# A change to a kernel

A Trainium2 kernel in Tile. Each change is traced through the code before it is run; then its result is given, and at the end why.

## The inputs

From the reference program:

~~~python
kernel_name = 'mk_sandwich_d1_jaxref_r4_343e3b'
_drawn_inputs = setup_inputs
def setup_inputs(seed: int=0):
    np.random.seed(seed)
    _w = jnp.asarray
    def _L0_attn_setup():
        import jax, jax.numpy as jnp
        import numpy as np
        H = 16
        G = 4
        THETA = 10000.0
        def _rope(x, cos, sin):
            x0 = x[..., ::2]
            x1 = x[..., 1::2]
            r0 = x0 * cos - x1 * sin
            r1 = x0 * sin + x1 * cos
            return jnp.stack([r0, r1], axis=-1).reshape(x.shape)
        key = jax.random.key(seed)
        ks = jax.random.split(key, 5)
        B, S, D = (2, 512, 256)
        return {'x': jax.random.normal(ks[0], (B, S, D), jnp.float32), 'Wq': jax.random.normal(ks[1], (D, D), jnp.float32) * 0.02, 'Wk': jax.random.normal(ks[2], (D, D // G), jnp.float32) * 0.02, 'Wv': jax.random.normal(ks[3], (D, D // G), jnp.float32) * 0.02, 'Wo': jax.random.normal(ks[4], (D, D), jnp.float32) * 0.02}
    _L0_attn_in = _L0_attn_setup()
    def _L0_ffn_setup():
        import jax, jax.numpy as jnp
        import numpy as np
        THRESH_FACTOR = 0.7
        def ternary_quantize(w):
            delta = THRESH_FACTOR * jnp.mean(jnp.abs(w))
            return jnp.where(w > delta, 1.0, jnp.where(w < -delta, -1.0, 0.0)).astype(w.dtype)
        key = jax.random.key(seed)
        k1, k2, k3 = jax.random.split(key, 3)
        B, S, D_IN, D_OUT = (8, 1024, 256, 256)
        inp = {'input': jax.random.normal(k1, (B, S, D_IN), dtype=jnp.float32), 'weight': jax.random.normal(k2, (D_OUT, D_IN), dtype=jnp.float32) * (1.0 / np.sqrt(D_IN)), 'alpha': jnp.ones((1,), dtype=jnp.float32), 'bias': jax.random.normal(k3, (D_OUT,), dtype=jnp.float32) * (1.0 / np.sqrt(D_IN))}
        return inp
    _L0_ffn_in = _L0_ffn_setup()
    _d = {'L0_attn_x': _L0_attn_in['x'], 'L0_attn_Wq': _L0_attn_in['Wq'], 'L0_attn_Wk': _L0_attn_in['Wk'], 'L0_attn_Wv': _L0_attn_in['Wv'], 'L0_attn_Wo': _L0_attn_in['Wo'], 'L0_ffn_weight': _L0_ffn_in['weight'], 'L0_ffn_alpha': _L0_ffn_in['alpha'], 'L0_ffn_bias': _L0_ffn_in['bias']}
    _x0 = _d['L0_attn_x']
    _d['L0_attn_x'] = jax.random.normal(jax.random.fold_in(jax.random.key(seed), 1), (8, 1024, 256), dtype=_x0.dtype)
    del _x0
    return _d
def setup_inputs(seed=0):
    import zlib
    import numpy as np
    out = dict(_drawn_inputs(seed))
    spreads = {}
    factors = {'L0_attn_Wq': 3.738, 'L0_attn_Wk': 3.697, 'L0_ffn_bias': 8.0}
    for name, (base, spread) in spreads.items():
        noise = np.random.default_rng([zlib.crc32(name.encode()), seed]).standard_normal(out[name].shape)
        drawn = base * np.exp(spread * noise) if base else spread * noise
        out[name] = jnp.asarray(drawn.astype(out[name].dtype))
    for name, factor in factors.items():
        out[name] = (out[name] * factor).astype(out[name].dtype)
    return out
~~~

## The kernel

This version passes the check below.

~~~python
from contextlib import ExitStack
import concourse.bass as bass
import concourse.tile as tile
from concourse import mybir
from concourse.masks import make_identity
from concourse._compat import with_exitstack
F32 = mybir.dt.float32
F32R = mybir.dt.float32r
AF = mybir.ActivationFunctionType
ALU = mybir.AluOpType
AX = mybir.AxisListType
PSUM = bass.MemoryType.PSUM
DRAM = bass.MemoryType.DRAM
P = 128
H = 16
HKV = 4
G = H // HKV
HD = 16
UT = 4
UQ = UT * P
EPS = 1e-5
THRESH_FACTOR = 0.7
@with_exitstack
def kernel_body(
    ctx: ExitStack,
    tc: tile.TileContext,
    x: bass.AP,
    w_q: bass.AP,
    w_k: bass.AP,
    w_v: bass.AP,
    w_o: bass.AP,
    ffn_w: bass.AP,
    alpha: bass.AP,
    bias: bass.AP,
    cos: bass.AP,
    sin: bass.AP,
    out: bass.AP,
):
    nc = tc.nc
    B, S, D = x.shape
    DK = HKV * HD
    ROT = D + DK
    QKV = ROT + DK
    ND = D // P
    NK = S // P
    UPB = S // UQ
    NU = B * UPB
    NROW = 3 * HD
    const = ctx.enter_context(tc.tile_pool(name="const", bufs=1))
    xp = ctx.enter_context(tc.tile_pool(name="xp", bufs=2))
    small = ctx.enter_context(tc.tile_pool(name="small", bufs=4))
    work = ctx.enter_context(tc.tile_pool(name="work", bufs=2))
    qkp = ctx.enter_context(tc.tile_pool(name="qkp", bufs=1))
    ep = ctx.enter_context(tc.tile_pool(name="ep", bufs=4))
    avp = ctx.enter_context(tc.tile_pool(name="avp", bufs=5))
    tailp = ctx.enter_context(tc.tile_pool(name="tailp", bufs=1))
    dram = ctx.enter_context(tc.tile_pool(name="dram", bufs=3, space=DRAM))
    ps_mx = ctx.enter_context(tc.tile_pool(name="ps_mx", bufs=2, space=PSUM))
    ps_e = ctx.enter_context(tc.tile_pool(name="ps_e", bufs=3, space=PSUM))
    ps_av = ctx.enter_context(tc.tile_pool(name="ps_av", bufs=1, space=PSUM))
    def load_x(u, tag, bufs):
        b, half = divmod(u, UPB)
        t = xp.tile([P, UT, D], F32, tag=tag, name=f"{tag}_{u}", bufs=bufs)
        nc.sync.dma_start(
            out=t, in_=x[b, half * UQ : (half + 1) * UQ, :].rearrange("(t p) d -> p t d", p=P)
        )
        return t
    x_sb = {0: load_x(0, "x", 2)}
    ident = const.tile([P, P], F32, name="ident")
    make_identity(nc, ident)
    mhalf = const.tile([P, 2], F32, name="mhalf")
    nc.gpsimd.memset(mhalf, -0.5)
    fill = const.tile([32, 2, P], F32, name="fill")
    for i, value in enumerate((0.0, -1.0)):
        nc.gpsimd.memset(fill[:, i, :], value)
    ident_r = const.tile([P, P], F32R, name="ident_r")
    nc.vector.tensor_copy(ident_r, ident)
    wqkv = tailp.tile([P, ND, QKV], F32, tag="hl0", name="wqkv")
    for src, lo, n in ((w_q, 0, D), (w_k, D, DK), (w_v, ROT, DK)):
        nc.scalar.dma_start(
            out=wqkv[:, :, lo : lo + n], in_=src.rearrange("(c p) n -> p c n", p=P)
        )
    cos_sb = const.tile([P, NK, ROT // 2], F32, name="cos_sb")
    sin_sb = const.tile([P, NK, ROT], F32, name="sin_sb")
    fill_d = dram.tile([2, 32 * P], F32, tag="fill", name="fill_d", bufs=1)
    for half in range(UPB):
        ts = slice(half * UT, (half + 1) * UT)
        nc.sync.dma_start(out=cos_sb[:, ts, :], in_=cos[:, ts, :])
        nc.sync.dma_start(out=sin_sb[:, ts, :], in_=sin[:, ts, :])
        if half == 0:
            nc.scalar.dma_start(out=fill_d.rearrange("i (p c) -> p i c", p=32), in_=fill)
            x_sb[1] = load_x(1, "x", 2)
    wo = tailp.tile([P, ND, D], F32, tag="hl1", name="wo")
    nc.scalar.dma_start(out=wo, in_=w_o.rearrange("(c p) n -> p c n", p=P))
    bias_bc = const.tile([P, D], F32, name="bias_bc")
    nc.scalar.dma_start(out=bias_bc, in_=bias.partition_broadcast(P))
    alpha_bc = const.tile([P, 1], F32, name="alpha_bc")
    nc.scalar.dma_start(out=alpha_bc, in_=alpha.partition_broadcast(P))
    k_st, v_aug, q_st = [], [], []
    for i in range(2):
        q_st.append(const.tile([P, G, 2, UQ], F32R, name=f"q_st{i}"))
    for i in range(3):
        k_st.append(const.tile([P, 2, S], F32R, name=f"k_st{i}"))
        v_aug.append(const.tile([P, NK, HKV, 32], F32, name=f"v_aug{i}"))
    def fill_rows(st, value, lo, n):
        width = st.shape[1] * st.shape[2] * (st.shape[3] if len(st.shape) > 3 else 1)
        for a in range(2):
            dst = st[64 * a + lo : 64 * a + lo + n].bitcast(F32)
            nc.sync.dma_start(
                out=dst.rearrange("p j c t -> p (j c t)" if len(st.shape) > 3 else "p c t -> p (c t)"),
                in_=fill_d[value : value + 1, 0:width].to_broadcast([n, width]),
            )
    def fill_constant_parts(i):
        fill_rows(k_st[i], 1, NROW, 64 - NROW)
        nc.gpsimd.memset(v_aug[i], 1.0)
        if i < 2:
            fill_rows(q_st[i], 0, NROW, 64 - NROW)
    def split(eng, hi, lo, src):
        if eng is nc.vector:
            nc.scalar.copy(hi, src)
        else:
            eng.tensor_scalar(hi, src, 1.0, 0.0, ALU.mult, ALU.add)
        eng.tensor_tensor(lo, src, hi.bitcast(F32), ALU.subtract)
    def split_weights(w, name):
        parts = [const.tile(list(w.shape), F32R, name=name + l) for l in "hl"]
        split(nc.vector, parts[0], parts[1], w)
        return parts
    spare = [1]
    def psum(shape, name, dtype=F32):
        if spare[0]:
            spare[0] += 1
            if spare[0] % 5 < 2:
                return ps_mx.tile(shape, dtype, tag="sm", name=name)
        return ps_e.tile(shape, dtype, tag="se", name=name)
    wt = const.tile([P, ND, D], F32R, name="wt")
    def prepare_ffn_weight():
        ones = work.tile([P, P], F32, tag="qt", name="ones")
        nc.gpsimd.memset(ones, 1.0)
        fw = tailp.tile([P, ND, D], F32, tag="a0", name="fw")
        nc.scalar.dma_start(out=fw, in_=ffn_w.rearrange("(c p) d -> p c d", p=P))
        part = small.tile([P, 1], F32, tag="part", name="part")
        nc.vector.tensor_reduce(part, fw, AX.XY, ALU.add, apply_absolute_value=True)
        tot = psum([P, 1], "tot")
        nc.tensor.matmul(tot, ones, part, start=True, stop=True)
        delta = small.tile([P, 2], F32, tag="delta", name="delta")
        nc.vector.tensor_scalar(
            delta[:, 0:1], tot, 1.0 / (D * D), THRESH_FACTOR, ALU.mult, ALU.mult
        )
        nc.vector.tensor_scalar(delta[:, 1:2], delta[:, 0:1], -1.0, None, ALU.mult)
        up = tailp.tile([P, ND, D], F32, tag="a1", name="up")
        down = tailp.tile([P, ND, D], F32, tag="x10", name="down")
        nc.vector.tensor_scalar(up, fw, delta[:, 0:1], None, ALU.is_gt)
        nc.vector.tensor_scalar(down, fw, delta[:, 1:2], None, ALU.is_lt)
        nc.vector.tensor_tensor(up, up, down, ALU.subtract)
        pt = psum([P, ND, D], "pt_w")
        for oc in range(ND):
            for dc in range(ND):
                nc.tensor.transpose(
                    pt[:, dc, oc * P : (oc + 1) * P], up[:, oc, dc * P : (dc + 1) * P], ident
                )
        nc.vector.tensor_copy(wt, pt)
    def ln_stats(src):
        mv = small.tile([P, 2, 2], F32, tag="mv", name="mv")
        for t in range(2):
            st = small.tile([P, 6], F32, tag="bnst", name="bnst")
            nc.vector.bn_stats(st, src[:, t, :])
            nc.vector.bn_aggr(mv[:, t, :], st)
        sc = small.tile([P, 2], F32, tag="lnsc", name="lnsc")
        nc.gpsimd.tensor_scalar(sc, mv[:, :, 1], EPS, 1.0, ALU.add, ALU.mult)
        nc.gpsimd.tensor_tensor(sc, sc, mhalf, ALU.pow)
        return mv, sc
    def ln_apply(eng, dst, src, stats):
        mv, sc = stats
        for t in range(2):
            eng.tensor_scalar(
                dst[:, t, :], src[:, t, :], mv[:, t, 0:1], sc[:, t : t + 1], ALU.subtract, ALU.mult
            )
    def transposed(src, tag, name):
        pt = psum([P, 2, ND, P], f"pt_{name}", F32R)
        for t in range(2):
            for c in range(ND):
                nc.tensor.transpose(pt[:, t, c, :], src[:, t, c * P : (c + 1) * P], ident_r)
        dst = work.tile([P, 2, ND, P], F32R, tag=tag, name=name)
        nc.scalar.copy(dst, pt.bitcast(F32))
        return dst
    TERMS = ((0, 0), (0, 1), (1, 0))
    def product(out, xt, t, w, terms=TERMS):
        steps = [(i, j, c) for i, j in terms for c in range(ND)]
        for k, (i, j, c) in enumerate(steps):
            nc.tensor.matmul(
                out, xt[i][:, t, c, :], w[j][:, c, :], start=(k == 0), stop=(k == len(steps) - 1)
            )
    dq = {}
    class Project:
        def __init__(self, u, eng):
            self.u, self.eng = u, eng
            self.b, self.half = divmod(u, UPB)
            self.xs, self.xt = [], {}
            xn = qkp.tile([P, UT, D], F32, tag="xn", name=f"xn_{u}")
            xs = qkp.tile([P, 2, UT, D], F32R, tag="hl", name=f"xs_{u}")
            for p in range(2):
                ts = slice(2 * p, 2 * p + 2)
                stats = ln_stats(x_sb[u][:, ts, :])
                ln_apply(eng, xn[:, ts, :], x_sb[u][:, ts, :], stats)
                split(eng, xs[:, 0, ts, :], xs[:, 1, ts, :], xn[:, ts, :])
                self.xs.append(xs[:, :, ts, :])
        def x(self, p, l):
            self.xt[p, l] = transposed(self.xs[p][:, l], f"xt{l}", f"xt{l}_{self.u}_{p}")
        def p(self, t):
            u, ts, eng = self.u, self.half * UT + t, self.eng
            if t == 0:
                self.rot = qkp.tile([P, UT, ROT], F32, tag="xn", name=f"rot_{u}")
            pq = psum([P, QKV], f"pq_{u}_{t}")
            product(pq, [self.xt[t // 2, l] for l in range(2)], t % 2, wqkv_s)
            nc.scalar.copy(
                v_aug[self.b % 3][:, ts, :, 0:HD],
                pq[:, ROT:].rearrange("p (r d) -> p r d", d=HD),
            )
            qk = pq[:, :ROT]
            if eng is not nc.vector:
                qk = work.tile([P, ROT], F32, tag="qk", name=f"qk_{u}_{t}")
                nc.scalar.copy(qk, pq[:, :ROT])
            rot = self.rot[:, t, :]
            eng.tensor_tensor(
                rot.rearrange("p (i e) -> p i e", e=2),
                qk.rearrange("p (i e) -> p i e", e=2),
                cos_sb[:, ts, :].unsqueeze(2).to_broadcast([P, ROT // 2, 2]),
                ALU.mult,
            )
            t2 = work.tile([P, ROT], F32, tag="t2", name=f"t2_{u}_{t}")
            eng.tensor_tensor(t2[:, 0::2], qk[:, 1::2], sin_sb[:, ts, 0::2], ALU.mult)
            eng.tensor_tensor(t2[:, 1::2], qk[:, 0::2], sin_sb[:, ts, 1::2], ALU.mult)
            eng.tensor_tensor(rot, rot, t2, ALU.add)
        def split(self, dst, pt, name):
            if self.eng is not nc.vector:
                qt = work.tile([P, UQ], F32, tag="qt", name=name)[: pt.shape[0]]
                if len(pt.shape) == 3:
                    qt = qt.rearrange("p (c k) -> p c k", c=ND)
                nc.scalar.copy(qt, pt)
                pt = qt
            split(self.eng, dst[:, 0], dst[:, 1], pt)
        def q(self, p):
            u = self.u
            if p == 0:
                self.hl = qkp.tile([P, 2, 3, UQ], F32R, tag="hl", name=f"hl_{u}")
            pt = psum([P, ND, 2 * P], f"ptq_{u}_{p}")
            for c in range(ND):
                for t in range(2):
                    nc.tensor.transpose(
                        pt[:, c, t * P : (t + 1) * P],
                        self.rot[:, 2 * p + t, c * P : (c + 1) * P],
                        ident,
                    )
            tok = slice(2 * p * P, 2 * (p + 1) * P)
            self.split(self.hl[:, :, 0:ND, tok], pt, f"qt_{u}_{p}")
        def k(self):
            u = self.u
            pt = psum([DK, UQ], f"ptk_{u}")
            for t in range(UT):
                nc.tensor.transpose(pt[:, t * P : (t + 1) * P], self.rot[:, t, D:ROT], ident)
            self.split(self.hl[:DK, :, ND, :], pt, f"kt_{u}")
            dk = dram.tile([2, DK, UQ], F32, tag="dk", name=f"dk_{u}")
            nc.sync.dma_start(
                out=dk.rearrange("l p t -> p l t"), in_=self.hl[:DK, :, ND, :].bitcast(F32)
            )
            dq[u] = dram.tile([2, P, ND, UQ], F32, tag="dq", name=f"dq_{u}")
            nc.sync.dma_start(
                out=dq[u].rearrange("l p c t -> p l c t"), in_=self.hl[:, :, 0:ND, :].bitcast(F32)
            )
            keys = slice(self.half * UQ, (self.half + 1) * UQ)
            src = dk.rearrange("l (r a d) t -> a l d r t", a=2, d=HD)
            for a in range(2):
                for band, l in enumerate((0, 0, 1)):
                    row = 64 * a + HD * band
                    nc.sync.dma_start(
                        out=k_st[self.b % 3][row : row + HD, :, keys].bitcast(F32), in_=src[a, l]
                    )
    def stack_queries(u):
        for a in range(2):
            for band, l in enumerate((0, 1, 0)):
                row = 64 * a + HD * band
                nc.sync.dma_start(
                    out=q_st[u % 2][row : row + HD].bitcast(F32),
                    in_=dq[u][l, 64 * a : 64 * a + 64].rearrange("(j d) c t -> d j c t", d=HD),
                )
        if u > 1:
            fill_rows(q_st[u % 2], 0, NROW, 2)
    mx = {}
    def max_step(k):
        if k < 2 * NK:
            q, m = divmod(k, UT)
            return q % 2, q // 2 * UT + m
        return divmod(k, NK)
    def max_half(k, r2):
        i, m = max_step(k)
        u, j = divmod(i, G)
        ch, t = divmod(m, UT)
        ks = k_st[(u // UPB) % 3]
        if m == 0 and r2 == 0:
            mx[i] = small.tile([P, 2, UT, 2, 2], F32, tag="mx", name=f"mx_{i}")
        sc = ps_mx.tile([P, 2, 512], F32, tag="sm", name=f"sm_{i}_{m}_{r2}")
        for a in range(2):
            rows = slice(64 * a, 64 * a + 64)
            nc.tensor.matmul(
                sc[:, a, :],
                q_st[u % 2][rows, j, r2, t * P : (t + 1) * P],
                ks[rows, r2, ch * 512 : (ch + 1) * 512],
                start=True,
                stop=True,
            )
        nc.vector.tensor_reduce(mx[i][:, ch, t, :, r2], sc, AX.X, ALU.max)
    mhl = {}
    def shift_split(i):
        m = mx.pop(i)
        mc = small.tile([P, UT, 2, 2], F32, tag="mc", name=f"mc_{i}")
        nc.vector.tensor_tensor(mc, m[:, 0], m[:, 1], ALU.max)
        hl = mhl[i] = small.tile([P, UT, 2, 2, 2], F32R, tag="mhl", name=f"mhl_{i}")
        nc.vector.tensor_copy(hl[:, :, :, 0, :], mc)
        nc.vector.tensor_tensor(
            hl[:, :, :, 1, :], mc, hl[:, :, :, 0, :].bitcast(F32), ALU.subtract
        )
    def shift_rows(i):
        u, j = divmod(i, G)
        hl = mhl.pop(i)
        pm = psum([8, UQ], f"pm_{i}", F32R)
        for t in range(UT):
            nc.tensor.transpose(
                pm[:, t * P : (t + 1) * P],
                hl[:, t].rearrange("p a l r -> p (a l r)"),
                ident_r,
            )
        mh = work.tile([8, UQ], F32, tag="mh", name=f"mh_{i}")
        nc.scalar.copy(mh, pm.bitcast(F32))
        for a in range(2):
            for l in range(2):
                row, src = 64 * a + NROW + l, 4 * a + 2 * l
                nc.sync.dma_start(
                    out=q_st[u % 2][row : row + 1, j, :, :].bitcast(F32), in_=mh[src : src + 2, :]
                )
    es, av_ps, av_sb = {}, {}, {}
    def exp_half(n, r2):
        i, kt = divmod(n, NK)
        u, j = divmod(i, G)
        ks = k_st[(u // UPB) % 3]
        e = es[n, r2] = ep.tile([P, 2, 512], F32, tag="e", name=f"e_{i}_{kt}_{r2}")
        for a in range(2):
            rows = slice(64 * a, 64 * a + 64)
            sc = ps_e.tile([P, 512], F32, tag="se", name=f"se_{i}_{kt}_{r2}_{a}")
            nc.tensor.matmul(
                sc,
                ks[rows, r2, kt * P : (kt + 1) * P],
                q_st[u % 2][rows, j, r2, :],
                start=True,
                stop=True,
            )
            nc.scalar.activation(e[:, a, :], sc, AF.Exp, scale=1.0 / D**0.5)
    def av_step(n):
        i, kt = divmod(n, NK)
        u, j = divmod(i, G)
        va = v_aug[(u // UPB) % 3]
        if kt == 0:
            av_ps[0] = ps_av.tile([P, UQ], F32, tag="av", name=f"av_{i}")
        e = [es.pop((n, r2)) for r2 in range(2)]
        for r in (1, 2, 3, 0):
            nc.tensor.matmul(
                av_ps[0][32 * r : 32 * r + 32, :],
                va[:, kt, r, :],
                e[r // 2][:, r % 2, :],
                start=(kt == 0),
                stop=(kt == NK - 1),
            )
        if kt == NK - 1:
            a = avp.tile([P, UQ], F32, tag="avsb", name=f"avsb_{i}")
            nc.scalar.copy(a, av_ps[0])
            av_sb[u, j] = a
    class Tail:
        def __init__(self, u, eng):
            self.u, self.eng = u, eng
            self.xr = load_x(u, "xr", 1)
            self.on, self.hl, self.xt, self.x1 = {}, {}, {}, {}
        def n(self, t):
            u, p = self.u, t // 2
            pt = psum([P, G, HKV, 32], f"po_{u}_{t}")
            for j in range(G):
                nc.tensor.transpose(
                    pt[:, j].rearrange("p r d -> p (r d)"),
                    av_sb[u, j][:, t * P : (t + 1) * P],
                    ident,
                )
            rec = small.tile([P, G, HKV], F32, tag="rec", name=f"rec_{u}_{t}")
            nc.vector.reciprocal(rec, pt[:, :, :, HD])
            if t % 2 == 0:
                self.on[p] = tailp.tile([P, 2, D], F32, tag=f"xn{p}", name=f"on_{u}_{p}")
            nc.vector.tensor_tensor(
                self.on[p][:, t % 2, :].rearrange("p (r j d) -> p j r d", r=HKV, d=HD),
                pt[:, :, :, 0:HD],
                rec.unsqueeze(3).to_broadcast([P, G, HKV, HD]),
                ALU.mult,
            )
            if t % 2:
                self.split(p, self.on[p])
        def split(self, p, src):
            hl = tailp.tile([P, 2, 2, D], F32R, tag=f"hl{p}", name=f"hl_{self.u}_{p}")
            split(self.eng, hl[:, 0], hl[:, 1], src)
            self.hl[p] = hl
        def o(self, p, l):
            self.xt[p, l] = transposed(self.hl[p][:, l], f"ot{l}", f"ot{l}_{self.u}_{p}")
        x = o
        def w(self, p):
            u, eng, ts = self.u, self.eng, slice(2 * p, 2 * p + 2)
            pa = psum([P, 2, D], f"pa_{u}_{p}")
            for t in range(2):
                product(pa[:, t, :], [self.xt[p, l] for l in range(2)], t, wo_s)
            a = tailp.tile([P, 2, D], F32, tag=f"a{p}", name=f"a_{u}_{p}")
            nc.scalar.copy(a, pa)
            ln_apply(eng, a, a, ln_stats(a))
            x1 = self.x1[p] = tailp.tile([P, 2, D], F32, tag=f"x1{p}", name=f"x1_{u}_{p}")
            eng.tensor_tensor(x1, a, self.xr[:, ts, :], ALU.add)
            xn = tailp.tile([P, 2, D], F32, tag=f"xn{p}", name=f"xn_{u}_{p}")
            ln_apply(eng, xn, x1, ln_stats(x1))
            self.split(p, xn)
        def f(self, p):
            u, eng = self.u, self.eng
            pf = psum([P, 2, D], f"pf_{u}_{p}")
            for t in range(2):
                product(
                    pf[:, t, :], [self.xt[p, l] for l in range(2)], t, [wt], ((0, 0), (1, 0))
                )
            f = tailp.tile([P, 2, D], F32, tag=f"a{p}", name=f"f_{u}_{p}")
            nc.scalar.activation(f, pf, AF.Identity, scale=alpha_bc)
            eng.tensor_tensor(f, f, bias_bc.unsqueeze(1).to_broadcast([P, 2, D]), ALU.add)
            ln_apply(eng, f, f, ln_stats(f))
            eng.tensor_tensor(self.x1[p], self.x1[p], f, ALU.add)
            b, half = divmod(u, UPB)
            lo = half * UQ + 2 * p * P
            nc.sync.dma_start(
                out=out[b, lo : lo + 2 * P, :].rearrange("(t p) d -> p t d", p=P), in_=self.x1[p]
            )
    LEAD = 13
    SPU = G * NK
    NSTEP = NU * SPU
    todo = {}
    def at(step, f, *args):
        assert step >= -LEAD
        todo.setdefault(step, []).append((f, args))
    projects, tails = {}, {}
    def begin_project(u, eng=nc.gpsimd):
        projects[u] = Project(u, eng)
    def begin_tail(u, eng=nc.gpsimd):
        tails[u] = Tail(u, eng)
    def part(of, u, name, *args):
        getattr(of[u], name)(*args)
    def load(u):
        x_sb[u] = load_x(u, "x", 2)
    P_PARTS = (
        (13, "x", 0, 0), (14, "x", 0, 1), (18, "x", 1, 0), (22, "x", 1, 1), (23, "p", 0),
        (24, "p", 1), (25, "p", 2), (26, "p", 3), (29, "q", 0), (30, "q", 1), (32, "k"),
    )
    T_PARTS = (
        (2, "n", 0), (3, "n", 1), (4, "n", 2), (5, "n", 3), (6, "o", 0, 0), (7, "o", 0, 1),
        (8, "w", 0), (9, "o", 1, 0), (10, "o", 1, 1), (11, "w", 1), (15, "x", 0, 0),
        (16, "x", 0, 1), (17, "f", 0), (19, "x", 1, 0), (20, "x", 1, 1), (21, "f", 1),
    )
    for k, (_, *p) in enumerate(P_PARTS):
        at(-LEAD + k // 2, part, projects, 1, *p)
        at(-LEAD + 6 + k // 2, part, projects, 2, *p)
    at(-LEAD + 6, stack_queries, 1)
    at(-LEAD + 2, begin_project, 2)
    at(-LEAD + 9, fill_constant_parts, 2)
    for u in range(3, NU):
        start = SPU * (u - 3)
        at(start - 3, load, u)
        at(start + 5, begin_project, u)
        for k, *p in P_PARTS:
            at(start + k, part, projects, u, *p)
    for u in range(2, NU):
        at(SPU * (u - 1) + 1, stack_queries, u)
    for u in range(NU - 1):
        start = SPU * (u + 1)
        at(start + 1, begin_tail, u)
        for k, *p in T_PARTS:
            at(start + k, part, tails, u, *p)
    with tc.manual_schedule(engines={mybir.EngineType.PE}):
        wqkv_s = split_weights(wqkv, "wqkv")
        begin_project(0, nc.vector)
        fill_constant_parts(0)
        for _, *p in P_PARTS:
            part(projects, 0, *p)
        stack_queries(0)
        begin_project(1)
        fill_constant_parts(1)
        wo_s = split_weights(wo, "wo")
        prepare_ffn_weight()
        load(2)
        spare[0] = 0
        due = {}
        for n in range(-LEAD, NSTEP + 1):
            k = n + LEAD
            for r2 in range(2):
                if 0 <= n < NSTEP:
                    exp_half(n, r2)
                if k < NSTEP:
                    max_half(k, r2)
                if r2 == 0 and n > 0:
                    av_step(n - 1)
            if k < NSTEP:
                i, m = max_step(k)
                if m == NK - 1:
                    shift_split(i)
                    due[k + (2 if i else 1)] = i
            if k in due:
                shift_rows(due.pop(k))
            for f, args in todo.pop(n, ()):
                f(*args)
        assert not todo and not due
        spare[0] = 1
        begin_tail(NU - 1, nc.vector)
        for _, *p in T_PARTS:
            part(tails, NU - 1, *p)
def _tables(S, D, DK):
    import numpy as np
    inv = np.float32(1.0) / np.float32(10000.0) ** (
        np.arange(0, D, 2, dtype=np.float32) / np.float32(D)
    )
    ang = np.arange(S, dtype=np.float32)[:, None] * inv[None, :]
    ang = np.concatenate([ang] + [ang[:, : HD // 2]] * (DK // HD), axis=1)
    c, s = np.cos(ang), np.sin(ang)
    sin = np.stack([-s, s], axis=-1).reshape(S, D + DK)
    return [
        np.ascontiguousarray(a.reshape(S // P, P, -1).transpose(1, 0, 2)).astype(np.float32)
        for a in (c, sin)
    ]
_INS = [
    "L0_attn_x",
    "L0_attn_Wq",
    "L0_attn_Wk",
    "L0_attn_Wv",
    "L0_attn_Wo",
    "L0_ffn_weight",
    "L0_ffn_alpha",
    "L0_ffn_bias",
]
def kernel(**inputs):
    import numpy as np
    import concourse.bacc as bacc
    from concourse.bass_utils import run_bass_kernel_spmd
    nc = bacc.Bacc("TRN2", target_bir_lowering=False, num_devices=1)
    given = {name: np.ascontiguousarray(inputs[name]) for name in _INS}
    shape = given["L0_attn_x"].shape
    cos, sin = _tables(shape[1], shape[2], given["L0_attn_Wk"].shape[1])
    given["rope_cos"], given["rope_sin"] = cos, sin
    arrays, args = {}, []
    for name, a in given.items():
        arrays[f"in_{name}"] = a
        args.append(
            nc.dram_tensor(
                f"in_{name}", a.shape, mybir.dt.from_np(a.dtype), kind="ExternalInput"
            ).ap()
        )
    args.append(nc.dram_tensor("out_x", shape, F32, kind="ExternalOutput").ap())
    with tile.TileContext(nc, schedule_with_timeline_sim=True) as tc:
        kernel_body(tc, *args)
    r = run_bass_kernel_spmd(nc, [arrays], core_ids=[0])
    return r.results[0]["out_x"]
~~~

## The check

Each version is built for the chip and then run in the instruction-level simulator with its race detector on. The run must end, and the outputs must be finite and agree with the reference within bounds. A version can fail by a data race, a semaphore race, a deadlock, NaN or inf, wrong values, a read of memory that it has not written, or a refusal by the build. The simulator fills memory that was never written with NaN and refuses most reads of bytes that still belong to an earlier tile. Tile gives a tile its slot at its first write; tiles of one tag take their slots in the order in which the code first writes them, while other ready work may be reordered; a deadlock over slots is found when the kernel is built.

## Change 1, to the kernel above

~~~diff
--- before.py
+++ after.py
@@ -77,7 +77,7 @@
     nc.vector.tensor_copy(ident_r, ident)
     wqkv = tailp.tile([P, ND, QKV], F32, tag="hl0", name="wqkv")
     for src, lo, n in ((w_q, 0, D), (w_k, D, DK), (w_v, ROT, DK)):
-        nc.scalar.dma_start(
+        nc.sync.dma_start(
             out=wqkv[:, :, lo : lo + n], in_=src.rearrange("(c p) n -> p c n", p=P)
         )
     cos_sb = const.tile([P, NK, ROT // 2], F32, name="cos_sb")
@@ -88,14 +88,14 @@
         nc.sync.dma_start(out=cos_sb[:, ts, :], in_=cos[:, ts, :])
         nc.sync.dma_start(out=sin_sb[:, ts, :], in_=sin[:, ts, :])
         if half == 0:
-            nc.scalar.dma_start(out=fill_d.rearrange("i (p c) -> p i c", p=32), in_=fill)
+            nc.sync.dma_start(out=fill_d.rearrange("i (p c) -> p i c", p=32), in_=fill)
             x_sb[1] = load_x(1, "x", 2)
     wo = tailp.tile([P, ND, D], F32, tag="hl1", name="wo")
-    nc.scalar.dma_start(out=wo, in_=w_o.rearrange("(c p) n -> p c n", p=P))
+    nc.sync.dma_start(out=wo, in_=w_o.rearrange("(c p) n -> p c n", p=P))
     bias_bc = const.tile([P, D], F32, name="bias_bc")
-    nc.scalar.dma_start(out=bias_bc, in_=bias.partition_broadcast(P))
+    nc.sync.dma_start(out=bias_bc, in_=bias.partition_broadcast(P))
     alpha_bc = const.tile([P, 1], F32, name="alpha_bc")
-    nc.scalar.dma_start(out=alpha_bc, in_=alpha.partition_broadcast(P))
+    nc.sync.dma_start(out=alpha_bc, in_=alpha.partition_broadcast(P))
     k_st, v_aug, q_st = [], [], []
     for i in range(2):
         q_st.append(const.tile([P, G, 2, UQ], F32R, name=f"q_st{i}"))
@@ -113,7 +113,7 @@
     def fill_constant_parts(i):
         fill_rows(k_st[i], 1, NROW, 64 - NROW)
         nc.gpsimd.memset(v_aug[i], 1.0)
-        if i < 2:
+        if i == 1:
             fill_rows(q_st[i], 0, NROW, 64 - NROW)
     def split(eng, hi, lo, src):
         if eng is nc.vector:
@@ -137,7 +137,7 @@
         ones = work.tile([P, P], F32, tag="qt", name="ones")
         nc.gpsimd.memset(ones, 1.0)
         fw = tailp.tile([P, ND, D], F32, tag="a0", name="fw")
-        nc.scalar.dma_start(out=fw, in_=ffn_w.rearrange("(c p) d -> p c d", p=P))
+        nc.sync.dma_start(out=fw, in_=ffn_w.rearrange("(c p) d -> p c d", p=P))
         part = small.tile([P, 1], F32, tag="part", name="part")
         nc.vector.tensor_reduce(part, fw, AX.XY, ALU.add, apply_absolute_value=True)
         tot = psum([P, 1], "tot")
@@ -165,15 +165,20 @@
             st = small.tile([P, 6], F32, tag="bnst", name="bnst")
             nc.vector.bn_stats(st, src[:, t, :])
             nc.vector.bn_aggr(mv[:, t, :], st)
-        sc = small.tile([P, 2], F32, tag="lnsc", name="lnsc")
-        nc.gpsimd.tensor_scalar(sc, mv[:, :, 1], EPS, 1.0, ALU.add, ALU.mult)
-        nc.gpsimd.tensor_tensor(sc, sc, mhalf, ALU.pow)
-        return mv, sc
-    def ln_apply(eng, dst, src, stats):
-        mv, sc = stats
+        sc = small.tile([P, 2, 2], F32, tag="lnsc", name="lnsc")
+        nc.gpsimd.tensor_scalar(sc[:, 1, :], mv[:, :, 1], EPS, 1.0, ALU.add, ALU.mult)
+        nc.gpsimd.tensor_tensor(sc[:, 1, :], sc[:, 1, :], mhalf, ALU.pow)
+        nc.gpsimd.tensor_scalar(sc[:, 0, :], mv[:, :, 0], -1.0, 0.0, ALU.mult, ALU.add)
+        return sc
+    def ln_apply(eng, dst, src, sc):
         for t in range(2):
             eng.tensor_scalar(
-                dst[:, t, :], src[:, t, :], mv[:, t, 0:1], sc[:, t : t + 1], ALU.subtract, ALU.mult
+                dst[:, t, :],
+                src[:, t, :],
+                sc[:, 0, t : t + 1],
+                sc[:, 1, t : t + 1],
+                ALU.add,
+                ALU.mult,
             )
     def transposed(src, tag, name):
         pt = psum([P, 2, ND, P], f"pt_{name}", F32R)
@@ -192,7 +197,7 @@
             )
     dq = {}
     class Project:
-        def __init__(self, u, eng):
+        def __init__(self, u, ln_eng, eng):
             self.u, self.eng = u, eng
             self.b, self.half = divmod(u, UPB)
             self.xs, self.xt = [], {}
@@ -201,8 +206,8 @@
             for p in range(2):
                 ts = slice(2 * p, 2 * p + 2)
                 stats = ln_stats(x_sb[u][:, ts, :])
-                ln_apply(eng, xn[:, ts, :], x_sb[u][:, ts, :], stats)
-                split(eng, xs[:, 0, ts, :], xs[:, 1, ts, :], xn[:, ts, :])
+                ln_apply(ln_eng, xn[:, ts, :], x_sb[u][:, ts, :], stats)
+                split(ln_eng, xs[:, 0, ts, :], xs[:, 1, ts, :], xn[:, ts, :])
                 self.xs.append(xs[:, :, ts, :])
         def x(self, p, l):
             self.xt[p, l] = transposed(self.xs[p][:, l], f"xt{l}", f"xt{l}_{self.u}_{p}")
@@ -259,6 +264,10 @@
             for t in range(UT):
                 nc.tensor.transpose(pt[:, t * P : (t + 1) * P], self.rot[:, t, D:ROT], ident)
             self.split(self.hl[:DK, :, ND, :], pt, f"kt_{u}")
+            if u > 0:
+                self.k_over_dram()
+        def k_over_dram(self):
+            u = self.u
             dk = dram.tile([2, DK, UQ], F32, tag="dk", name=f"dk_{u}")
             nc.sync.dma_start(
                 out=dk.rearrange("l p t -> p l t"), in_=self.hl[:DK, :, ND, :].bitcast(F32)
@@ -275,6 +284,51 @@
                     nc.sync.dma_start(
                         out=k_st[self.b % 3][row : row + HD, :, keys].bitcast(F32), in_=src[a, l]
                     )
+    def stack_first(pr):
+        sel = ep.tile([P, 2, G, P], F32R, tag="e", name="sel")
+        nc.vector.memset(sel.bitcast(F32), 0.0)
+        rows = sel.rearrange("p l j (a b d) -> p l j a b d", a=2, d=HD)
+        eye = ident.rearrange("p (a j d) -> p j a d", a=2, d=HD)
+        for j in range(G):
+            nc.vector.tensor_copy(
+                rows[:, 0, j, :, 0:3:2, :],
+                eye[:, j].unsqueeze(2).to_broadcast([P, 2, 2, HD]),
+            )
+            nc.vector.tensor_copy(rows[:, 1, j, :, 1, :], eye[:, j])
+        selk = ep.tile([DK, 2, 2, P], F32R, tag="e", name="selk")
+        nc.vector.memset(selk.bitcast(F32), 0.0)
+        rows = selk.rearrange("p l r (a b d) -> p l r a b d", a=2, d=HD)
+        eye = ident[:DK, :DK].rearrange("p (r a d) -> p r a d", a=2, d=HD)
+        for r in range(2):
+            nc.vector.tensor_copy(
+                rows[:, 0, r, :, 0:2, :], eye[:, r].unsqueeze(2).to_broadcast([DK, 2, 2, HD])
+            )
+            nc.vector.tensor_copy(rows[:, 1, r, :, 2, :], eye[:, r])
+        return sel, selk
+    def pick_rows(pr, sels):
+        sel, selk = sels
+        def picked(weights, parts, name):
+            ps = psum([P, UQ], name)
+            for l in range(2):
+                nc.tensor.matmul(ps, weights[l], parts[l], start=(l == 0), stop=(l == 1))
+            return ps
+        for r in range(2):
+            ps = picked(
+                [selk[:, l, r, :] for l in range(2)],
+                [pr.hl[:DK, l, ND, :] for l in range(2)],
+                f"pk_{r}",
+            )
+            for a in range(2):
+                rows = slice(64 * a, 64 * a + NROW)
+                (nc.vector.tensor_copy, nc.scalar.copy)[a](k_st[0][rows, r, 0:UQ], ps[rows])
+        for j in range(G):
+            for c in range(ND):
+                ps = picked(
+                    [sel[:, l, j, :] for l in range(2)],
+                    [pr.hl[:, l, c, :] for l in range(2)],
+                    f"pq_{j}_{c}",
+                )
+                (nc.vector.tensor_copy, nc.scalar.copy)[c](q_st[0][:, j, c, :], ps)
     def stack_queries(u):
         for a in range(2):
             for band, l in enumerate((0, 1, 0)):
@@ -444,12 +498,16 @@
         assert step >= -LEAD
         todo.setdefault(step, []).append((f, args))
     projects, tails = {}, {}
-    def begin_project(u, eng=nc.gpsimd):
-        projects[u] = Project(u, eng)
+    def begin_project(u, ln_eng=nc.gpsimd, eng=nc.gpsimd):
+        projects[u] = Project(u, ln_eng, eng)
     def begin_tail(u, eng=nc.gpsimd):
         tails[u] = Tail(u, eng)
     def part(of, u, name, *args):
         getattr(of[u], name)(*args)
+    wo_s = []
+    def prepare_weights():
+        wo_s.extend(split_weights(wo, "wo"))
+        prepare_ffn_weight()
     def load(u):
         x_sb[u] = load_x(u, "x", 2)
     P_PARTS = (
@@ -463,9 +521,11 @@
     )
     for k, (_, *p) in enumerate(P_PARTS):
         at(-LEAD + k // 2, part, projects, 1, *p)
-        at(-LEAD + 6 + k // 2, part, projects, 2, *p)
+        at((-5, -5, -4, -4, -1, -1, -1, -1, 2, 3, 4)[k], part, projects, 2, *p)
     at(-LEAD + 6, stack_queries, 1)
-    at(-LEAD + 2, begin_project, 2)
+    at(-LEAD + 3, begin_project, 2)
+    at(-LEAD + 6, prepare_weights)
+    at(-LEAD + 9, fill_constant_parts, 1)
     at(-LEAD + 9, fill_constant_parts, 2)
     for u in range(3, NU):
         start = SPU * (u - 3)
@@ -481,16 +541,16 @@
         for k, *p in T_PARTS:
             at(start + k, part, tails, u, *p)
     with tc.manual_schedule(engines={mybir.EngineType.PE}):
+        begin_project(0, nc.vector, nc.vector)
         wqkv_s = split_weights(wqkv, "wqkv")
-        begin_project(0, nc.vector)
         fill_constant_parts(0)
-        for _, *p in P_PARTS:
+        for _, *p in P_PARTS[:8]:
             part(projects, 0, *p)
-        stack_queries(0)
-        begin_project(1)
-        fill_constant_parts(1)
-        wo_s = split_weights(wo, "wo")
-        prepare_ffn_weight()
+        begin_project(1, nc.vector)
+        sels = stack_first(projects[0])
+        for _, *p in P_PARTS[8:]:
+            part(projects, 0, *p)
+        pick_rows(projects[0], sels)
         load(2)
         spare[0] = 0
         due = {}
~~~

### Trace

1. The diff, hunk by hunk.
   - Loads of `wqkv`, `fill_d`, `wo`, `bias_bc`, `alpha_bc` and `fw` move from `nc.scalar` to `nc.sync`.
   - `fill_constant_parts` fills only `q_st[1]`; `q_st[0]` loses its zero rows 48..63 and 112..127.
   - `ln_stats` returns one `sc` [P,2,2] (tag `lnsc`, 16 bytes) holding the negated mean and the reciprocal deviation. `ln_apply` adds, then multiplies.
   - `Project` takes `ln_eng` and `eng`.
   - `k()` skips DRAM for u=0; `k_over_dram` holds the old text.
   - `stack_first` builds `sel` and `selk` in `ep`, tag `e`. `pick_rows` fills `k_st[0]` and `q_st[0]` by matmul.
   - `prepare_weights` runs at step -7, project 2 begins at -10 with parts at (-5,-5,-4,-4,-1,-1,-1,-1,2,3,4), and fill 1 runs at -4.
   - In the prologue, `begin_project(1, nc.vector)` now stands before the `q`, `q`, `k` parts of project 0, and `pick_rows` follows them.

2. Queues. Do the moved loads lose an order? The Trainium skill's DMA page says that DMAs from SP and ACT run on the same 16 engines and that only the completion semaphore orders them. Tile draws those waits from tile accesses, on either queue. `fill_d` is still written by a traced DMA before `fill_rows` reads it. Closed.

3. Layer norm. The old form was (x - mean)*r. The new form is (x + (-mean))*r, with `sc[:, 0, :]` = mean * -1 + 0. Both [P,1] scalars are F32 from one tile. `sc[:, 1, :]` is written before the `pow` reads it. The values are equal. Closed.

4. `sel`. The old query stack took row 64a+16j+d of chunk c, with bands (hi, lo, hi). `eye = ident.rearrange("p (a j d) -> p j a d", a=2, d=HD)` gives j=4, and `eye[:, j]` is one where p = 64a+16j+d. Columns (a b d) have b=4: hi goes to b=0 and 2 (`0:3:2`), lo to b=1, and b=3 stays zero from the memset. The copy is [P,2,2,16] on both sides. The matmul therefore yields the old rows 0..47 and 64..111, and exact zeros in 48..63 and 112..127, which replaces the dropped fill. `stack_queries(2)` re-zeroes rows 48 and 49, as before. Closed.

5. `selk`. The old key source was "(r a d)" with bands (hi, hi, lo). `eye` has r=2, a=2, d=16 on 64 partitions; b 0:2 takes hi and b=2 takes lo. `ps[rows]` starts at 0 or 64 and spans 48 rows. `k_st[0]` rows 48..63 of each half keep -1 from `fill_rows`. Each output is 512 F32, one bank. `sel` is 2*4*128*4 = 4096 bytes and `selk` is 2048, while an `e` tile is 4096, so that tag does not grow. The printed lines do not show how the builder judges a memset through `bitcast(F32)` ahead of an F32R matmul. No finding.

6. Fill 1 at -4. `q_st[1]` is first read by `max_half` at i=4, k=32, n=19. `v_aug[1]` gets HD columns from project 2's `p` at -1, after the memset. `k_st[1]` gets keys at step 4. Closed.

7. The `qkp` slots. `qkp` has `bufs=1`. Tag `xn` serves `xn_u` and `rot_u`; tag `hl` serves `xs_u` and `hl_u`. First writes in the new prologue's code order are:
   - `begin_project(0)`: `xn_0`, `xs_0`.
   - `P_PARTS[:8]` (four `x`, four `p`): `rot_0`.
   - `begin_project(1)`: `xn_1`, `xs_1`.
   - `P_PARTS[8:]` (`q`, `q`, `k`): `hl_0`.
   
   Tag `xn` runs xn_0, rot_0, xn_1. Tag `hl` runs xs_0, xs_1, hl_0. Previously it ran xs_0, hl_0, xs_1.

8. Does `xn_1` get its slot? It waits for the last reads of `rot_0`, which are the transposes in `q(0)`, `q(1)` and `k()`. Those write three PSUM tiles. With `spare` on, `psum` alternates over 2 `sm` and 3 `se` slots, so PE can issue all three without an evacuation. Then `rot_0` is free, `xn_1` is written, and `xs_1` takes the only `hl` slot. That link closes.

9. Does `hl_0` get its slot? Its first write is the scalar copy in `split(self.eng, dst[:, 0], dst[:, 1], pt)`, after `xs_1` in the tag's order. It needs `xs_1` released. The readers of `xs_1` are the transposes of `transposed(self.xs[p][:, l], ...)` for project 1, placed by `at(-LEAD + k // 2, part, projects, 1, *p)` at steps -13 and -12, inside the loop.

10. What does PE do before step -13? The engine is under `tc.manual_schedule(engines={mybir.EngineType.PE})`, so its order is the code's. `pick_rows(projects[0], sels)` comes first, and its first matmul reads `pr.hl[:DK, l, ND, :]`, which is `hl_0`. The cycle is: pick matmul waits for the write of `hl_0`; `hl_0` waits for the slot of `xs_1`; `xs_1` waits for transposes that stand behind the pick matmul on PE. `max_half(0, ...)` also needs `q_st[0]` from the pick and stands ahead of those transposes.

11. Could `hl_0` go before `xs_1`? Its data is ready earlier, since `xn_1` waits for `rot_0`. Tiles of one tag are first written in code order, however, so readiness does not swap them.

12. Project 2. Project 1's `q` is at -9, `k` at -8; `begin_project(2)` at -10 puts `xs_2` before `hl_1`. The `xs_2` transposes are now at -5 and -4. `max_step(8)` gives (0, 4), so ch=1: at n=-5 `max_half(8, ...)` reads keys 512.. of `k_st[0]`, which `projects[1].k()` fills from `hl_1`. `max_half` precedes the todo list of its step, and `hl_1` waits for transposes at -4. This is a second cycle of the same kind. With the old steps -7 and -6 the transposes came before n=-5, and `hl_1` had no earlier PE reader, so the old inversion resolved.

13. `prepare_weights` at -7 draws `tot` and `pt_w` from `se`, and `wo_s` is filled before `Tail.w` at step 40. Harmless.

14. Weighing. The selection arithmetic, zero rows and layer norm hold. The slot order of `hl` in a one-buffer pool does not: step 10 closes a cycle through PE's fixed order on every schedule that keeps tag order, and step 12 adds another. The build is expected to find the slot deadlock before anything runs. The remaining doubt is whether the order inside a tag is as strict as stated.

Verdict before the run: it deadlocks (chance of passing: 22 in 100).

### Result

The version deadlocked.

~~~text
DeadlockException: Deadlock detected!
Tile xr_1_3276 (needed by I-3277, InstDMACopy from kernel.py::64) is waiting for a slot of tag 'xr' of pool 'xp' (bufs=1); all of that tag's slots are held by xr_0_1949.
Tile hl_0_303 (needed by I-309, InstTensorCopy from kernel.py::120) is waiting for a slot of tag 'hl' of pool 'qkp' (bufs=1); all of that tag's slots are held by xs_1_256.
Tile x_4_1804 (needed by I-1805, InstDMACopy from kernel.py::64) is waiting for a slot of tag 'x' of pool 'xp' (bufs=2); all of that tag's slots are held by x_2_367, x_3_686.
If the tiles on a line above must be live at the same time, raise bufs= for their tag or give some of them another tag.
  line 621, in kernel: with tile.TileContext(nc, schedule_with_timeline_sim=True) as tc:
~~~

## Trying a fix

Steps 9 and 10 found it: `hl_0_303` is refused the one `hl` slot, held by `xs_1_256`. Step 12 names the same slip between `xs_2` and `hl_1`, mended too. The `xr_1_3276` and `x_4_1804` lines are likely followers of the stalled PE.

~~~diff
--- before.py
+++ after.py
@@ -524,5 +524,5 @@
         at((-5, -5, -4, -4, -1, -1, -1, -1, 2, 3, 4)[k], part, projects, 2, *p)
     at(-LEAD + 6, stack_queries, 1)
-    at(-LEAD + 3, begin_project, 2)
+    at(-LEAD + 5, begin_project, 2)
     at(-LEAD + 6, prepare_weights)
     at(-LEAD + 9, fill_constant_parts, 1)
@@ -547,9 +547,9 @@
         for _, *p in P_PARTS[:8]:
             part(projects, 0, *p)
-        begin_project(1, nc.vector)
         sels = stack_first(projects[0])
         for _, *p in P_PARTS[8:]:
             part(projects, 0, *p)
         pick_rows(projects[0], sels)
+        begin_project(1, nc.vector)
         load(2)
         spare[0] = 0
~~~

Tag `hl` now runs `xs_0`, `hl_0`, `xs_1`, `hl_1`, `xs_2`, `hl_2`. Each slot is released by PE work or DMAs that need nothing later. At step -8, project 1's `k` is listed before project 2 begins, and `xs_2` is not transposed until -5. No space is added. The remaining risk is a fault the deadlock hid, chiefly the F32R selection tiles cleared through `bitcast(F32)`, or another slot cycle around `prepare_weights`. Chance of passing: 77 in 100.

The patched version passed the check.

The run confirms that the two moves together build and give values within bounds; nothing was run on a chip. The move of project 2, from -10 to -8, had no run of its own. The fault is cured, and both layer norms now stand later in the code than change 1 placed them. The forecast's "PE work or DMAs" is incomplete: the subtraction in `split`, on VectorE or GpSimd, also reads these `hl` tiles. From project 3 on, `at(start + 5, begin_project, u)` already follows the previous `k`.

## Why change 1 failed

The deciding rule, that tiles of one tag are first written in code order, comes from the stated check; PE's fixed order comes from `manual_schedule` in the code. Before the change `hl_0` was safe in the shared one-buffer tag, because project 0's `k` part stood ahead of `begin_project(1)`.

On a chip. The build stops while the instructions are being ordered, so no program exists and nothing reaches a chip.

The trace in hindsight. Steps 7 to 10 decided it. Step 11's reading, that readiness does not swap tiles of one tag, is borne out. Step 9's list of the readers of `xs_1` leaves out the subtraction in `split`; the cycle is the same with it.

Step 13's "Harmless" is false for this version. `ones` in `prepare_weights` shares tag `qt` of `work` (two slots) with `qt_1_0`, `qt_1_1` and `kt_1`. Those first two cannot be released while `hl_1` waits for `xs_2`, so the `tot` matmul at -7 would wait ahead of the `xs_2` transposes on PE. That cycle goes once `hl_1` no longer stands behind `xs_2`.

Step 12's second cycle holds on a recount. No run showed either of these two alone, since the first cycle already stops the build. The patched version has neither: `begin_project` for 2 stands at -8, listed after project 1's `k` of the same step.

Step 5 left open how the builder treats a memset through `bitcast(F32)` before an F32R matmul; the patched version keeps those lines and passes, so the build accepts them.

To carry over. When a change reorders work whose tiles share a tag, list the first writes of that tag in code order against its slots, and check that no access needed to free a slot stands on a fixed-order engine behind work that depends on the tile waiting for that slot.
